# A change to a kernel

A Trainium2 kernel in raw Bass. Each change is traced through the code before it is run; then its result is given, and at the end why.

## The inputs

From the reference program:

~~~python
kernel_name = 'mk_dlrm_tower_d1_rec_r8_b3b4ac'
~~~

The reference program's inputs, by name, type and shape:

~~~text
dense_ctx: float32 [512, 16]
ids: int32 [512, 40]
tbl_0: float32 [1000, 32]
tbl_1: float32 [125000, 32]
tbl_2: float32 [1250, 32]
tbl_3: float32 [1000, 32]
tbl_4: float32 [12500, 32]
tbl_5: float32 [1000, 32]
tbl_6: float32 [125000, 32]
tbl_7: float32 [12500, 32]
tbl_8: float32 [1250, 32]
tbl_9: float32 [125000, 32]
tbl_10: float32 [1250, 32]
tbl_11: float32 [1250, 32]
tbl_12: float32 [1250, 32]
tbl_13: float32 [1000, 32]
tbl_14: float32 [1000, 32]
tbl_15: float32 [12500, 32]
tbl_16: float32 [1250, 32]
tbl_17: float32 [1250, 32]
tbl_18: float32 [1250, 32]
tbl_19: float32 [1250, 32]
tbl_20: float32 [1250, 32]
tbl_21: float32 [12500, 32]
tbl_22: float32 [1250, 32]
tbl_23: float32 [12500, 32]
tbl_24: float32 [1250, 32]
tbl_25: float32 [1000, 32]
tbl_26: float32 [1250, 32]
tbl_27: float32 [1000, 32]
tbl_28: float32 [12500, 32]
tbl_29: float32 [1250, 32]
tbl_30: float32 [125000, 32]
tbl_31: float32 [125000, 32]
tbl_32: float32 [12500, 32]
tbl_33: float32 [1250, 32]
tbl_34: float32 [1250, 32]
tbl_35: float32 [1000, 32]
tbl_36: float32 [1250, 32]
tbl_37: float32 [1000, 32]
tbl_38: float32 [12500, 32]
tbl_39: float32 [1250, 32]
W_top1: float32 [32, 512]
b_top1: float32 [512]
W_top2: float32 [512, 256]
b_top2: float32 [256]
W_top3: float32 [256, 1]
L0_rec_W: float32 [780, 32, 32]
L0_rec_dense_w: float32 [780, 16]
L0_rec_dense_b: float32 [16]
L0_rec_gamma: float32 [16]
L0_rec_beta: float32 [16]
~~~

## The kernel

This version passes the check below.

~~~python
import numpy as np
import concourse.bass as bass
from concourse import mybir
from contextlib import ExitStack
B, F, E, D = 512, 40, 32, 16
CTX = 16
N1, N2 = 512, 256
LN_EPS = 0.001
P = 128
BT = B // P
R = P // E
G = F // R
ROWS_OF = [sum(range(1, j + 1)) for j in range(G)]
NBR = G * (G + 1) // 2
def build(nc, ids, tables, w_nat, w_dense, dense_b, gamma, beta, ctx_in, w1, b1, w2, b2, w3,
          ident_in, sel_in, out):
    fp32, i32 = mybir.dt.float32, mybir.dt.int32
    ALU, ACT, AX = mybir.AluOpType, mybir.ActivationFunctionType, mybir.AxisListType
    with ExitStack() as ctx:
        def sb(name, shape, dt=fp32):
            return ctx.enter_context(nc.sbuf_tensor(name, shape, dt))
        def pb(name, shape, dt=fp32):
            return ctx.enter_context(nc.psum_tensor(name, shape, dt))
        def sem(name):
            return ctx.enter_context(nc.semaphore(name))
        ids_sb = sb("ids_sb", [P, F, BT], i32)
        emb = sb("emb", [P, 2, BT, R, E])
        xT = sb("xT", [P, G, B])
        w_sb = sb("w_sb", [P, 2, G, P])
        wd_sb = sb("wd_sb", [P, NBR * R, D])
        prod = sb("prod", [P, 3, R, B])
        ident = sb("ident", [P, P])
        sel = sb("sel", [P, D])
        hT = sb("hT", [P, B])
        ones = sb("ones", [1, P])
        db_sb = sb("db_sb", [1, D])
        gcol = sb("gcol", [D + CTX, 1])
        bcol = sb("bcol", [D + CTX, 1])
        w1_sb = sb("w1_sb", [D + CTX, N1])
        b1_sb = sb("b1_sb", [P, N1 // P])
        w2_sb = sb("w2_sb", [P, N1 // P, N2])
        b2_sb = sb("b2_sb", [P, N2 // P])
        w3_sb = sb("w3_sb", [P, N2 // P])
        h_sb = sb("h_sb", [P, BT, D])
        sq = sb("sq", [P, BT, D])
        stat = sb("stat", [P, 4, BT])
        eps = sb("eps", [P, 1])
        warm = sb("warm", [P, 1])
        cat = sb("cat", [P, BT, D + CTX])
        catT = sb("catT", [D + CTX, B])
        a1 = sb("a1", [P, N1 // P, B])
        a2 = sb("a2", [P, N2 // P, B])
        y_sb = sb("y_sb", [1, B])
        t_ps = [pb(f"t_ps{i}", [P, 2, B]) for i in range(2)]
        hT_ps = pb("hT_ps", [P, B])
        x_ps = pb("x_ps", [P, B])
        m_ps = [pb(f"m_ps{i}", [P, B]) for i in range(2)]
        ids_in = sem("ids_in")
        gathered = [sem(f"gathered{j}") for j in range(G)]
        w_in = [sem(f"w_in{i}") for i in range(2)]
        consts_in = sem("consts_in")
        memset_done = sem("memset_done")
        x_turned = sem("x_turned")
        x_kept = sem("x_kept")
        t_ready = sem("t_ready")
        prod_ready = sem("prod_ready")
        summed = sem("summed")
        top_in = sem("top_in")
        h_copied = sem("h_copied")
        hb_ready = sem("hb_ready")
        ln = sem("ln")
        std_ready = sem("std_ready")
        cat_ready = sem("cat_ready")
        cat_turned = sem("cat_turned")
        catT_ready = sem("catT_ready")
        l1_ready = sem("l1_ready")
        a1_ready = sem("a1_ready")
        l2_ready = sem("l2_ready")
        a2_ready = sem("a2_ready")
        y_ready = sem("y_ready")
        y_kept = sem("y_kept")
        stored = sem("stored")
        block = ctx.enter_context(nc.Block())
        steps = [(J, I) for J in range(G) for I in range(J + 1)]
        width = {s: R if s[1] < s[0] else R - 1 for s in steps}
        NH = 2 * len(steps)
        @block.sync
        def _(sp):
            sp.dma_start(ids_sb[:], ids).then_inc(ids_in, 16)
            sp.dma_start(ident[:], ident_in).then_inc(consts_in, 16)
            for j in range(R):
                sp.dma_start(wd_sb[j * E:(j + 1) * E].rearrange("p k d -> p (k d)"),
                             w_dense[j:j + 1, :].to_broadcast([E, NBR * R * D])).then_inc(consts_in, 16)
            for J in range(G):
                if J >= 2:
                    sp.wait_ge(t_ready, 2 * ROWS_OF[J - 1])
                sp.dma_start(w_sb[:, J % 2, 0:J + 1, :],
                             w_nat[:, ROWS_OF[J] * P:(ROWS_OF[J] + J + 1) * P]
                             .rearrange("p (i c) -> p i c", c=P)).then_inc(w_in[J % 2], 16)
                if J == 1:
                    sp.wait_ge(memset_done, 1)
                    for dst, src in ((sel[:], sel_in), (db_sb[:], dense_b), (gcol[0:D], gamma),
                                     (bcol[0:D], beta), (w1_sb[:], w1), (b1_sb[:], b1),
                                     (w2_sb[:], w2.rearrange("(k p) n -> p k n", p=P)), (b2_sb[:], b2),
                                     (w3_sb[:], w3),
                                     (cat[:, :, D:], ctx_in.rearrange("(t p) c -> p t c", p=P))):
                        sp.dma_start(dst, src).then_inc(top_in, 16)
            sp.wait_ge(y_kept, 1)
            sp.dma_start(out, y_sb[:]).then_inc(stored, 16)
            sp.wait_ge(stored, 16)
        CONSTS1 = 16 * (1 + R)
        CONSTS = 16 * 10
        @block.gpsimd
        def _(pool):
            pool.wait_ge(ids_in, 16)
            for J in range(G):
                if J >= 2:
                    pool.wait_ge(x_turned, J - 1)
                for t in range(BT):
                    for r in range(R):
                        f = J * R + r
                        pool.indirect_dma_start(
                            emb[:, J % 2, t, r, :], None, tables[f],
                            bass.IndirectOffsetOnAxis(ap=ids_sb[:, f, t:t + 1], axis=0),
                        ).then_inc(gathered[J], 16)
        @block.scalar
        def _(act):
            act.wait_ge(memset_done, 1)
            act.activation(warm[:], eps[:], ACT.Sqrt)
            for J in range(G):
                act.wait_ge(x_turned, J + 1)
                act.activation(xT[:, J, :], x_ps[:], ACT.Copy).then_inc(x_kept, 1)
            act.wait_ge(summed, len(steps))
            for c in range(2):
                act.activation(hT[c * E:c * E + D, :], hT_ps[c * E:c * E + D, :], ACT.Copy).then_inc(h_copied, 1)
            act.wait_ge(ln, 4)
            act.activation(stat[:, 2, :], stat[:, 1, :], ACT.Sqrt, bias=eps[:], scale=1.0 / D).then_inc(std_ready, 1)
            act.wait_ge(cat_turned, 1)
            act.wait_ge(top_in, CONSTS)
            act.activation(catT[:], x_ps[0:D + CTX, :], ACT.Identity, bias=bcol[:], scale=gcol[:]).then_inc(catT_ready, 1)
            for c in range(N1 // P):
                act.wait_ge(l1_ready, c + 1)
                act.activation(a1[:, c, :], m_ps[c % 2][:], ACT.Relu, bias=b1_sb[:, c:c + 1]).then_inc(a1_ready, 1)
            for c in range(N2 // P):
                act.wait_ge(l2_ready, c + 1)
                act.activation(a2[:, c, :], m_ps[c % 2][:], ACT.Relu, bias=b2_sb[:, c:c + 1]).then_inc(a2_ready, 1)
            act.wait_ge(y_ready, 1)
            act.activation(y_sb[:], x_ps[0:1, :], ACT.Copy).then_inc(y_kept, 1)
        @block.vector
        def _(dve):
            dve.memset(hT[:], 0.0)
            dve.memset(ones[:], 1.0)
            dve.memset(gcol[:], 1.0)
            dve.memset(bcol[:], 0.0)
            dve.memset(eps[:], LN_EPS).then_inc(memset_done, 1)
            h = 0
            for s, (J, I) in enumerate(steps):
                for half in range(2):
                    n = min(2, width[J, I] - 2 * half)
                    dve.wait_ge(t_ready, h + 1)
                    if half == 0 and I == 0:
                        dve.wait_ge(x_kept, J + 1)
                    if half == 0 and s >= 3:
                        dve.wait_ge(summed, s - 2)
                    dve.tensor_tensor(
                        prod[:, s % 3, 2 * half:2 * half + n, :], t_ps[h % 2][:, 0:n, :],
                        xT[:, J:J + 1, :].to_broadcast([P, n, B]), ALU.mult).then_inc(prod_ready, 1)
                    h += 1
            dve.wait_ge(summed, len(steps))
            for c in range(2, R):
                dve.tensor_copy(hT[c * E:c * E + D, :], hT_ps[c * E:c * E + D, :]).then_inc(h_copied, 1)
            dve.wait_ge(hb_ready, 1)
            hb = m_ps[0][:, 0:BT * D].rearrange("p (t d) -> p t d", d=D)
            dve.tensor_reduce(stat[:, 0, :], hb, AX.X, ALU.add).then_inc(ln, 1)
            dve.wait_ge(ln, 1)
            dve.tensor_scalar(stat[:, 3, :], stat[:, 0, :], 1.0 / D, None, ALU.mult).then_inc(ln, 1)
            dve.wait_ge(ln, 2)
            dve.tensor_tensor(h_sb[:], hb, stat[:, 3, :].unsqueeze(2).to_broadcast([P, BT, D]), ALU.subtract).then_inc(ln, 1)
            dve.wait_ge(ln, 3)
            dve.tensor_tensor(sq[:], h_sb[:], h_sb[:], ALU.mult).then_inc(cat_ready, 1)
            dve.wait_ge(cat_ready, 1)
            dve.tensor_reduce(stat[:, 1, :], sq[:], AX.X, ALU.add).then_inc(ln, 1)
            dve.wait_ge(std_ready, 1)
            dve.reciprocal(stat[:, 0, :], stat[:, 2, :]).then_inc(ln, 1)
            dve.wait_ge(ln, 5)
            dve.tensor_tensor(cat[:, :, 0:D], h_sb[:], stat[:, 0, :].unsqueeze(2).to_broadcast([P, BT, D]), ALU.mult).then_inc(cat_ready, 1)
        @block.tensor
        def _(pe):
            h = 0
            opened = set()
            def reduce_step(s):
                J, I = steps[s]
                pe.wait_ge(prod_ready, 2 * (s + 1))
                for q in range(width[J, I]):
                    final = (s == len(steps) - 1) if q < R - 1 else (s == len(steps) - 2)
                    last = pe.matmul(hT_ps[q * E:q * E + D, :], wd_sb[:, s * R + q, :], prod[:, s % 3, q, :],
                                     start=q not in opened, stop=final)
                    opened.add(q)
                last.then_inc(summed, 1)
            pe.wait_ge(consts_in, CONSTS1)
            for s, (J, I) in enumerate(steps):
                if I == 0:
                    pe.wait_ge(gathered[J], 16 * R * BT)
                    if J >= 1:
                        pe.wait_ge(x_kept, J)
                    for t in range(BT):
                        last = pe.transpose(x_ps[:, t * P:(t + 1) * P],
                                            emb[:, J % 2, t, :, :].rearrange("p r e -> p (r e)"), ident[:])
                    last.then_inc(x_turned, 1)
                    pe.wait_ge(x_kept, J + 1)
                    pe.wait_ge(w_in[J % 2], 16 * (J // 2 + 1))
                for half in range(2):
                    n = min(2, width[J, I] - 2 * half)
                    if h >= 2:
                        pe.wait_ge(prod_ready, h - 1)
                    for k in range(n):
                        q = 2 * half + k
                        last = pe.matmul(t_ps[h % 2][:, k, :], w_sb[q * E:(q + 1) * E, J % 2, I, :],
                                         xT[q * E:(q + 1) * E, I, :], start=True, stop=True)
                    last.then_inc(t_ready, 1)
                    h += 1
                if s >= 1:
                    reduce_step(s - 1)
            reduce_step(len(steps) - 1)
            pe.wait_ge(h_copied, R)
            pe.wait_ge(top_in, CONSTS)
            for t in range(BT):
                o = m_ps[0][:, t * D:(t + 1) * D]
                pe.matmul(o, hT[:, t * P:(t + 1) * P], sel[:], start=True, stop=False)
                last = pe.matmul(o, ones[:], db_sb[:], start=False, stop=True)
            last.then_inc(hb_ready, 1)
            pe.wait_ge(cat_ready, 2)
            for t in range(BT):
                last = pe.transpose(x_ps[0:D + CTX, t * P:(t + 1) * P], cat[:, t, :], ident[:])
            last.then_inc(cat_turned, 1)
            pe.wait_ge(catT_ready, 1)
            for c in range(N1 // P):
                if c >= 2:
                    pe.wait_ge(a1_ready, c - 1)
                pe.matmul(m_ps[c % 2][:], w1_sb[:, c * P:(c + 1) * P], catT[:], start=True, stop=True).then_inc(l1_ready, 1)
            pe.wait_ge(a1_ready, N1 // P)
            for c in range(N2 // P):
                for k in range(N1 // P):
                    last = pe.matmul(m_ps[c % 2][:], w2_sb[:, k, c * P:(c + 1) * P], a1[:, k, :],
                                     start=k == 0, stop=k == N1 // P - 1)
                last.then_inc(l2_ready, 1)
            for k in range(N2 // P):
                pe.wait_ge(a2_ready, k + 1)
                last = pe.matmul(x_ps[0:1, :], w3_sb[:, k:k + 1], a2[:, k, :], start=k == 0, stop=k == N2 // P - 1)
            last.then_inc(y_ready, 1)
def kernel(**inputs):
    import concourse.bacc as bacc
    from concourse.bass_utils import run_bass_kernel_spmd
    a = {k: np.ascontiguousarray(v) for k, v in inputs.items()}
    arrays = {}
    arrays["ids"] = np.ascontiguousarray(a["ids"].reshape(BT, P, F).transpose(1, 2, 0).astype(np.int32, copy=False))
    for f in range(F):
        arrays[f"tbl_{f}"] = a[f"tbl_{f}"]
    pair = np.full((F, F), -1)
    pair[np.triu_indices(F, 1)] = np.arange(F * (F - 1) // 2)
    w_nat = np.zeros((R, E, NBR, R, E), a["L0_rec_W"].dtype)
    w_dense = np.zeros((R, NBR, R, D), a["L0_rec_dense_w"].dtype)
    for J in range(G):
        for I in range(J + 1):
            for q in range(R):
                for r in range(R):
                    p = pair[I * R + q, J * R + r]
                    if p >= 0:
                        w_nat[q, :, ROWS_OF[J] + I, r, :] = a["L0_rec_W"][p]
                        w_dense[r, ROWS_OF[J] + I, q, :] = a["L0_rec_dense_w"][p]
    arrays["w_nat"] = w_nat.reshape(P, NBR * P)
    arrays["w_dense"] = w_dense.reshape(R, NBR * R * D)
    arrays["dense_b"] = a["L0_rec_dense_b"].reshape(1, D)
    arrays["gamma"] = a["L0_rec_gamma"].reshape(D, 1)
    arrays["beta"] = a["L0_rec_beta"].reshape(D, 1)
    arrays["ctx_in"] = a["dense_ctx"]
    arrays["w1"] = a["W_top1"]
    arrays["b1"] = np.ascontiguousarray(a["b_top1"].reshape(N1 // P, P).T)
    arrays["w2"] = a["W_top2"]
    arrays["b2"] = np.ascontiguousarray(a["b_top2"].reshape(N2 // P, P).T)
    arrays["w3"] = np.ascontiguousarray(a["W_top3"].reshape(N2 // P, P).T)
    arrays["ident_in"] = np.eye(P, dtype=np.float32)
    arrays["sel_in"] = np.concatenate([np.eye(E, D, dtype=np.float32)] * R, axis=0)
    nc = bacc.Bacc("TRN2", target_bir_lowering=False, num_devices=1)
    ap = {n: nc.dram_tensor(n, v.shape, mybir.dt.from_np(v.dtype), kind="ExternalInput").ap() for n, v in arrays.items()}
    out = nc.dram_tensor("out", (B, 1), mybir.dt.float32, kind="ExternalOutput").ap()
    tables = [ap.pop(f"tbl_{f}") for f in range(F)]
    build(nc, tables=tables, out=out.rearrange("b o -> o b"), **ap)
    r = run_bass_kernel_spmd(nc, [arrays], core_ids=[0])
    return r.results[0]["out"]
~~~

## The check

Each version is built for the chip and then run in the instruction-level simulator with its race detector on. The run must end, and the outputs must be finite and agree with the reference within bounds. A version can fail by a data race, a semaphore race, a deadlock, NaN or inf, wrong values, a read of memory that it has not written, or a refusal by the build. The simulator fills memory that was never written with NaN and refuses most reads of bytes that still belong to an earlier tile. The race detector takes semaphore waits and drains, with what follows from them, as order. Queue order serves between TensorE's matmuls and transposes, except in the row-tile case below; on another engine it does not order a compute instruction's write after an earlier compute instruction's read, whatever the distance. It also counts as data races, when nothing orders them, two engines on one PSUM bank and 32-partition quadrant, reads included; two matmuls from different row tiles of one tiling mode into one bank and quadrant; and two Pool instructions in which different Q7 cores both read or both write the same 16 partitions, the cores being counted from each operand's start partition. A wait on an engine's compute instruction covers its earlier compute instructions. Most reads of SBUF or PSUM bytes last written under another tensor's name are refused, padding included.

## Change 1, to the kernel above

~~~diff
--- before.py
+++ after.py
@@ -12,9 +12,15 @@
 G = F // R
 ROWS_OF = [sum(range(1, j + 1)) for j in range(G)]
 NBR = G * (G + 1) // 2
+HALVES = 2
+BH = B // HALVES
+TH = BH // P
+CR = 5
+NC = NBR // CR
+HIGH_BITS = 0xFFFFF000
 def build(nc, ids, tables, w_nat, w_dense, dense_b, gamma, beta, ctx_in, w1, b1, w2, b2, w3,
-          ident_in, sel_in, out):
-    fp32, i32 = mybir.dt.float32, mybir.dt.int32
+          ident_in, sel_in, w_parts, out):
+    fp32, f32r, i32, u32 = mybir.dt.float32, mybir.dt.float32r, mybir.dt.int32, mybir.dt.uint32
     ALU, ACT, AX = mybir.AluOpType, mybir.ActivationFunctionType, mybir.AxisListType
     with ExitStack() as ctx:
         def sb(name, shape, dt=fp32):
@@ -23,52 +29,69 @@
             return ctx.enter_context(nc.psum_tensor(name, shape, dt))
         def sem(name):
             return ctx.enter_context(nc.semaphore(name))
+        w_stack = sb("w_stack", [P, R, NBR, P], f32r)
+        x_stack = sb("x_stack", [P, G, R, BH], f32r)
+        xT = sb("xT", [P, 3, BH])
+        emb = sb("emb", [P, 3, TH, R, E])
+        emb_parts = sb("emb_parts", [P, 2, TH, R, 2, 2 * E])
+        wd_sb = sb("wd_sb", [P, NBR * R, D])
+        prod = sb("prod", [P, 3, R, BH])
         ids_sb = sb("ids_sb", [P, F, BT], i32)
-        emb = sb("emb", [P, 2, BT, R, E])
-        xT = sb("xT", [P, G, B])
-        w_sb = sb("w_sb", [P, 2, G, P])
-        wd_sb = sb("wd_sb", [P, NBR * R, D])
-        prod = sb("prod", [P, 3, R, B])
         ident = sb("ident", [P, P])
+        early = sb("early", [P, 4 * CR * P])
+        w_low = early[:, 0:2 * CR * P].rearrange("p (u c) -> p u c", u=2)
+        w_high = early[:, 2 * CR * P:].rearrange("p (u c) -> p u c", u=2)
+        w2_sb = early[:, 0:N1 // P * N2].rearrange("p (k n) -> p k n", n=N2)
+        a1 = early[:, N1 // P * N2:N1 // P * (N2 + BH)].rearrange("p (k b) -> p k b", b=BH)
+        a2 = early[:, N1 // P * (N2 + BH):].rearrange("p (k b) -> p k b", b=BH)
+        w1_sb = sb("w1_sb", [D + CTX, N1])
         sel = sb("sel", [P, D])
-        hT = sb("hT", [P, B])
+        hT = sb("hT", [P, BH])
         ones = sb("ones", [1, P])
         db_sb = sb("db_sb", [1, D])
         gcol = sb("gcol", [D + CTX, 1])
         bcol = sb("bcol", [D + CTX, 1])
-        w1_sb = sb("w1_sb", [D + CTX, N1])
         b1_sb = sb("b1_sb", [P, N1 // P])
-        w2_sb = sb("w2_sb", [P, N1 // P, N2])
         b2_sb = sb("b2_sb", [P, N2 // P])
         w3_sb = sb("w3_sb", [P, N2 // P])
-        h_sb = sb("h_sb", [P, BT, D])
-        sq = sb("sq", [P, BT, D])
-        stat = sb("stat", [P, 4, BT])
+        h_sb = sb("h_sb", [P, TH, D])
+        sq = sb("sq", [P, TH, D])
+        total = sb("total", [P, TH])
+        mean = sb("mean", [P, TH])
+        var = sb("var", [P, TH])
+        std = sb("std", [P, TH])
+        rstd = sb("rstd", [P, TH])
         eps = sb("eps", [P, 1])
         warm = sb("warm", [P, 1])
         cat = sb("cat", [P, BT, D + CTX])
-        catT = sb("catT", [D + CTX, B])
-        a1 = sb("a1", [P, N1 // P, B])
-        a2 = sb("a2", [P, N2 // P, B])
-        y_sb = sb("y_sb", [1, B])
-        t_ps = [pb(f"t_ps{i}", [P, 2, B]) for i in range(2)]
-        hT_ps = pb("hT_ps", [P, B])
-        x_ps = pb("x_ps", [P, B])
-        m_ps = [pb(f"m_ps{i}", [P, B]) for i in range(2)]
+        catT = sb("catT", [D + CTX, BH])
+        y_sb = sb("y_sb", [1, BH])
+        t_ps = [pb(f"t_ps{i}", [P, R, BH]) for i in range(2)]
+        hT_ps = pb("hT_ps", [P, HALVES, BH])
+        x_ps = [pb(f"x_ps{i}", [P, 2, BH]) for i in range(2)]
+        top_ps = pb("top_ps", [P, 2, BH])
         ids_in = sem("ids_in")
-        gathered = [sem(f"gathered{j}") for j in range(G)]
+        gathered = [sem(f"gathered{g}") for g in range(HALVES * G)]
         w_in = [sem(f"w_in{i}") for i in range(2)]
+        w_split = sem("w_split")
+        w_stored = [sem(f"w_stored{i}") for i in range(2)]
+        w_stacked = [sem(f"w_stacked{c}") for c in range(NC)]
         consts_in = sem("consts_in")
+        top_in = sem("top_in")
         memset_done = sem("memset_done")
+        high_ready = sem("high_ready")
+        w_high_ready = sem("w_high_ready")
+        x_split = sem("x_split")
+        x_doubled = sem("x_doubled")
         x_turned = sem("x_turned")
         x_kept = sem("x_kept")
         t_ready = sem("t_ready")
         prod_ready = sem("prod_ready")
         summed = sem("summed")
-        top_in = sem("top_in")
         h_copied = sem("h_copied")
         hb_ready = sem("hb_ready")
         ln = sem("ln")
+        var_ready = sem("var_ready")
         std_ready = sem("std_ready")
         cat_ready = sem("cat_ready")
         cat_turned = sem("cat_turned")
@@ -81,173 +104,299 @@
         y_kept = sem("y_kept")
         stored = sem("stored")
         block = ctx.enter_context(nc.Block())
-        steps = [(J, I) for J in range(G) for I in range(J + 1)]
-        width = {s: R if s[1] < s[0] else R - 1 for s in steps}
-        NH = 2 * len(steps)
+        NG = HALVES * G
+        NS = HALVES * NBR
+        FILLS = R // 2 + 1
+        CONSTS = 16 * (1 + R)
+        TOP = 16 * 10
+        def blocks(I, J):
+            return R if I < J else R - 1
+        def top_stage(half, J):
+            return J - 1 if half == 1 and 1 <= J <= TOP_STAGES else None
+        TOP_STAGES = 5
         @block.sync
         def _(sp):
             sp.dma_start(ids_sb[:], ids).then_inc(ids_in, 16)
+            def load(c):
+                if c >= 2:
+                    sp.wait_ge(w_stored[c % 2], 32 * (c // 2))
+                sp.dma_start(w_low[:, c % 2, :], w_nat[:, c * CR * P:(c + 1) * CR * P]).then_inc(w_in[c % 2], 16)
+            def store(c):
+                sp.wait_ge(w_split, c + 1)
+                cols = slice(c * CR * P, (c + 1) * CR * P)
+                sp.dma_start(w_parts[0, :, cols], w_high[:, c % 2, :]).then_inc(w_stored[c % 2], 16)
+                sp.dma_start(w_parts[1, :, cols], w_low[:, c % 2, :]).then_inc(w_stored[c % 2], 16)
+            def stack(c):
+                sp.wait_ge(w_stored[c % 2], 32 * (c // 2 + 1))
+                for slot in range(4):
+                    src = w_parts[slot // 2, :, c * CR * P:(c + 1) * CR * P]
+                    sp.dma_start(w_stack[slot * E:(slot + 1) * E, :, c * CR:(c + 1) * CR, :].bitcast(fp32)
+                                 .rearrange("e q k c -> e q (k c)"),
+                                 src.rearrange("(q e) c -> e q c", e=E)).then_inc(w_stacked[c], 16)
+            load(0)
+            load(1)
             sp.dma_start(ident[:], ident_in).then_inc(consts_in, 16)
-            for j in range(R):
-                sp.dma_start(wd_sb[j * E:(j + 1) * E].rearrange("p k d -> p (k d)"),
-                             w_dense[j:j + 1, :].to_broadcast([E, NBR * R * D])).then_inc(consts_in, 16)
-            for J in range(G):
-                if J >= 2:
-                    sp.wait_ge(t_ready, 2 * ROWS_OF[J - 1])
-                sp.dma_start(w_sb[:, J % 2, 0:J + 1, :],
-                             w_nat[:, ROWS_OF[J] * P:(ROWS_OF[J] + J + 1) * P]
-                             .rearrange("p (i c) -> p i c", c=P)).then_inc(w_in[J % 2], 16)
-                if J == 1:
-                    sp.wait_ge(memset_done, 1)
-                    for dst, src in ((sel[:], sel_in), (db_sb[:], dense_b), (gcol[0:D], gamma),
-                                     (bcol[0:D], beta), (w1_sb[:], w1), (b1_sb[:], b1),
-                                     (w2_sb[:], w2.rearrange("(k p) n -> p k n", p=P)), (b2_sb[:], b2),
-                                     (w3_sb[:], w3),
-                                     (cat[:, :, D:], ctx_in.rearrange("(t p) c -> p t c", p=P))):
-                        sp.dma_start(dst, src).then_inc(top_in, 16)
-            sp.wait_ge(y_kept, 1)
-            sp.dma_start(out, y_sb[:]).then_inc(stored, 16)
-            sp.wait_ge(stored, 16)
-        CONSTS1 = 16 * (1 + R)
-        CONSTS = 16 * 10
+            for c in range(NC):
+                store(c)
+                stack(c)
+                if c + 2 < NC:
+                    load(c + 2)
+                if c == 0:
+                    for j in range(R):
+                        sp.dma_start(wd_sb[j * E:(j + 1) * E].rearrange("p k d -> p (k d)"),
+                                     w_dense[j:j + 1, :].to_broadcast([E, NBR * R * D])).then_inc(consts_in, 16)
+            sp.wait_ge(memset_done, 1)
+            for c in (NC - 2, NC - 1):
+                sp.wait_ge(w_stored[c % 2], 32 * (c // 2 + 1))
+            for dst, src in ((sel[:], sel_in), (db_sb[:], dense_b), (gcol[0:D], gamma),
+                             (bcol[0:D], beta), (w1_sb[:], w1), (b1_sb[:], b1),
+                             (w2_sb, w2.rearrange("(k p) n -> p k n", p=P)), (b2_sb[:], b2),
+                             (w3_sb[:], w3),
+                             (cat[:, :, D:], ctx_in.rearrange("(t p) c -> p t c", p=P))):
+                sp.dma_start(dst, src).then_inc(top_in, 16)
+            for half in range(HALVES):
+                sp.wait_ge(y_kept, half + 1)
+                sp.dma_start(out[:, half * BH:(half + 1) * BH], y_sb[:]).then_inc(stored, 16)
+            sp.wait_ge(stored, 16 * HALVES)
         @block.gpsimd
         def _(pool):
             pool.wait_ge(ids_in, 16)
-            for J in range(G):
-                if J >= 2:
-                    pool.wait_ge(x_turned, J - 1)
-                for t in range(BT):
+            for g in range(NG):
+                half, J = divmod(g, G)
+                if g >= 3:
+                    pool.wait_ge(x_split, g - 2)
+                    pool.wait_ge(x_turned, FILLS * (g - 2))
+                for t in range(TH):
                     for r in range(R):
                         f = J * R + r
                         pool.indirect_dma_start(
-                            emb[:, J % 2, t, r, :], None, tables[f],
-                            bass.IndirectOffsetOnAxis(ap=ids_sb[:, f, t:t + 1], axis=0),
-                        ).then_inc(gathered[J], 16)
+                            emb[:, g % 3, t, r, :], None, tables[f],
+                            bass.IndirectOffsetOnAxis(ap=ids_sb[:, f, half * TH + t:half * TH + t + 1], axis=0),
+                        ).then_inc(gathered[g], 16)
         @block.scalar
         def _(act):
+            def double_group(g):
+                act.wait_ge(x_split, g + 1)
+                if g >= 2:
+                    act.wait_ge(x_turned, FILLS * (g - 1))
+                act.activation(emb_parts[:, g % 2, :, :, 1, :], emb_parts[:, g % 2, :, :, 0, :],
+                               ACT.Copy).then_inc(x_doubled, 1)
+            def keep_group(g):
+                J = g % G
+                for k in range(FILLS):
+                    n = FILLS * g + k
+                    act.wait_ge(x_turned, n + 1)
+                    if k < FILLS - 1:
+                        act.activation(x_stack[:, J, 2 * k:2 * k + 2, :], x_ps[n % 2][:], ACT.Copy).then_inc(x_kept, 1)
+                    else:
+                        if g >= 3:
+                            act.wait_ge(prod_ready, NBR * ((g - 3) // G) + ROWS_OF[(g - 3) % G] + (g - 3) % G + 1)
+                        act.activation(xT[:, g % 3, :], x_ps[n % 2][:, 0, :], ACT.Copy).then_inc(x_kept, 1)
+            def top(half, stage):
+                if stage == 0:
+                    act.wait_ge(summed, NBR * (half + 1))
+                    for c in range(2):
+                        act.activation(hT[c * E:c * E + D, :], hT_ps[c * E:c * E + D, half, :],
+                                       ACT.Copy).then_inc(h_copied, 1)
+                if stage == 1:
+                    act.wait_ge(var_ready, half + 1)
+                    act.activation(std[:], var[:], ACT.Sqrt, bias=eps[:], scale=1.0 / D).then_inc(std_ready, 1)
+                if stage == 2:
+                    act.wait_ge(cat_turned, half + 1)
+                    if half == 0:
+                        act.wait_ge(top_in, TOP)
+                    act.activation(catT[:], top_ps[0:D + CTX, 1, :], ACT.Identity, bias=bcol[:],
+                                   scale=gcol[:]).then_inc(catT_ready, 1)
+                if stage == 3:
+                    for c in range(N1 // P):
+                        act.wait_ge(l1_ready, N1 // P * half + c + 1)
+                        act.activation(a1[:, c, :], top_ps[:, c % 2, :], ACT.Relu, bias=b1_sb[:, c:c + 1]).then_inc(a1_ready, 1)
+                if stage == 4:
+                    for c in range(N2 // P):
+                        act.wait_ge(l2_ready, N2 // P * half + c + 1)
+                        act.activation(a2[:, c, :], top_ps[:, c % 2, :], ACT.Relu, bias=b2_sb[:, c:c + 1]).then_inc(a2_ready, 1)
+                    act.wait_ge(y_ready, half + 1)
+                    if half == 1:
+                        act.wait_ge(stored, 16)
+                    act.activation(y_sb[:], top_ps[0:1, 0, :], ACT.Copy).then_inc(y_kept, 1)
             act.wait_ge(memset_done, 1)
             act.activation(warm[:], eps[:], ACT.Sqrt)
-            for J in range(G):
-                act.wait_ge(x_turned, J + 1)
-                act.activation(xT[:, J, :], x_ps[:], ACT.Copy).then_inc(x_kept, 1)
-            act.wait_ge(summed, len(steps))
-            for c in range(2):
-                act.activation(hT[c * E:c * E + D, :], hT_ps[c * E:c * E + D, :], ACT.Copy).then_inc(h_copied, 1)
-            act.wait_ge(ln, 4)
-            act.activation(stat[:, 2, :], stat[:, 1, :], ACT.Sqrt, bias=eps[:], scale=1.0 / D).then_inc(std_ready, 1)
-            act.wait_ge(cat_turned, 1)
-            act.wait_ge(top_in, CONSTS)
-            act.activation(catT[:], x_ps[0:D + CTX, :], ACT.Identity, bias=bcol[:], scale=gcol[:]).then_inc(catT_ready, 1)
-            for c in range(N1 // P):
-                act.wait_ge(l1_ready, c + 1)
-                act.activation(a1[:, c, :], m_ps[c % 2][:], ACT.Relu, bias=b1_sb[:, c:c + 1]).then_inc(a1_ready, 1)
-            for c in range(N2 // P):
-                act.wait_ge(l2_ready, c + 1)
-                act.activation(a2[:, c, :], m_ps[c % 2][:], ACT.Relu, bias=b2_sb[:, c:c + 1]).then_inc(a2_ready, 1)
-            act.wait_ge(y_ready, 1)
-            act.activation(y_sb[:], x_ps[0:1, :], ACT.Copy).then_inc(y_kept, 1)
+            for g in range(NG):
+                half, J = divmod(g, G)
+                double_group(g)
+                keep_group(g)
+                if top_stage(half, J - 1) is not None:
+                    top(0, top_stage(half, J - 1))
+            for stage in range(TOP_STAGES):
+                top(1, stage)
         @block.vector
         def _(dve):
+            def split_chunk(c):
+                dve.wait_ge(w_in[c % 2], 16 * (c // 2 + 1))
+                if c >= 2:
+                    dve.wait_ge(w_stored[c % 2], 32 * (c // 2))
+                dve.tensor_scalar(w_high[:, c % 2, :].bitcast(u32), w_low[:, c % 2, :].bitcast(u32),
+                                  HIGH_BITS, None, ALU.bitwise_and).then_inc(w_high_ready, 1)
+                dve.wait_ge(w_high_ready, c + 1)
+                dve.tensor_tensor(w_low[:, c % 2, :], w_low[:, c % 2, :], w_high[:, c % 2, :],
+                                  ALU.subtract).then_inc(w_split, 1)
+            def split_group(g):
+                dve.wait_ge(gathered[g], 16 * R * TH)
+                if g >= 2:
+                    dve.wait_ge(x_turned, FILLS * (g - 1))
+                x = emb[:, g % 3].rearrange("p t r e -> p (t r) e")
+                parts = emb_parts[:, g % 2, :, :, 0, :].rearrange("p t r (s e) -> p (t r) s e", e=E)
+                dve.tensor_scalar(parts[:, :, 0, :].bitcast(u32), x.bitcast(u32), HIGH_BITS, None,
+                                  ALU.bitwise_and).then_inc(high_ready, 1)
+                dve.wait_ge(high_ready, g + 1)
+                dve.tensor_tensor(parts[:, :, 1, :], x, parts[:, :, 0, :], ALU.subtract).then_inc(x_split, 1)
+            def top(half, stage):
+                if stage == 0:
+                    dve.wait_ge(summed, NBR * (half + 1))
+                    for c in range(2, R):
+                        dve.tensor_copy(hT[c * E:c * E + D, :], hT_ps[c * E:c * E + D, half, :]).then_inc(h_copied, 1)
+                if stage == 1:
+                    hb = top_ps[:, 0, 0:TH * D].rearrange("p (t d) -> p t d", d=D)
+                    dve.wait_ge(hb_ready, half + 1)
+                    dve.tensor_reduce(total[:], hb, AX.X, ALU.add).then_inc(ln, 1)
+                    dve.wait_ge(ln, 5 * half + 1)
+                    dve.tensor_scalar(mean[:], total[:], 1.0 / D, None, ALU.mult).then_inc(ln, 1)
+                    dve.wait_ge(ln, 5 * half + 2)
+                    dve.tensor_tensor(h_sb[:], hb, mean[:].unsqueeze(2).to_broadcast([P, TH, D]),
+                                      ALU.subtract).then_inc(ln, 1)
+                    dve.wait_ge(ln, 5 * half + 3)
+                    dve.tensor_tensor(sq[:], h_sb[:], h_sb[:], ALU.mult).then_inc(ln, 1)
+                    dve.wait_ge(ln, 5 * half + 4)
+                    dve.tensor_reduce(var[:], sq[:], AX.X, ALU.add).then_inc(var_ready, 1)
+                    dve.wait_ge(std_ready, half + 1)
+                    dve.reciprocal(rstd[:], std[:]).then_inc(ln, 1)
+                    dve.wait_ge(ln, 5 * half + 5)
+                    dve.tensor_tensor(cat[:, half * TH:(half + 1) * TH, 0:D], h_sb[:],
+                                      rstd[:].unsqueeze(2).to_broadcast([P, TH, D]), ALU.mult).then_inc(cat_ready, 1)
             dve.memset(hT[:], 0.0)
             dve.memset(ones[:], 1.0)
             dve.memset(gcol[:], 1.0)
             dve.memset(bcol[:], 0.0)
             dve.memset(eps[:], LN_EPS).then_inc(memset_done, 1)
-            h = 0
-            for s, (J, I) in enumerate(steps):
-                for half in range(2):
-                    n = min(2, width[J, I] - 2 * half)
-                    dve.wait_ge(t_ready, h + 1)
-                    if half == 0 and I == 0:
-                        dve.wait_ge(x_kept, J + 1)
-                    if half == 0 and s >= 3:
+            chunk = 0
+            while chunk < 3:
+                split_chunk(chunk)
+                chunk += 1
+            split_group(0)
+            s = 0
+            for g in range(NG):
+                half, J = divmod(g, G)
+                for I in range(J + 1):
+                    if I == J and g + 1 < NG:
+                        split_group(g + 1)
+                    dve.wait_ge(t_ready, s + 1)
+                    if I == 0:
+                        dve.wait_ge(x_kept, FILLS * (g + 1))
+                    if s >= 3:
                         dve.wait_ge(summed, s - 2)
-                    dve.tensor_tensor(
-                        prod[:, s % 3, 2 * half:2 * half + n, :], t_ps[h % 2][:, 0:n, :],
-                        xT[:, J:J + 1, :].to_broadcast([P, n, B]), ALU.mult).then_inc(prod_ready, 1)
-                    h += 1
-            dve.wait_ge(summed, len(steps))
-            for c in range(2, R):
-                dve.tensor_copy(hT[c * E:c * E + D, :], hT_ps[c * E:c * E + D, :]).then_inc(h_copied, 1)
-            dve.wait_ge(hb_ready, 1)
-            hb = m_ps[0][:, 0:BT * D].rearrange("p (t d) -> p t d", d=D)
-            dve.tensor_reduce(stat[:, 0, :], hb, AX.X, ALU.add).then_inc(ln, 1)
-            dve.wait_ge(ln, 1)
-            dve.tensor_scalar(stat[:, 3, :], stat[:, 0, :], 1.0 / D, None, ALU.mult).then_inc(ln, 1)
-            dve.wait_ge(ln, 2)
-            dve.tensor_tensor(h_sb[:], hb, stat[:, 3, :].unsqueeze(2).to_broadcast([P, BT, D]), ALU.subtract).then_inc(ln, 1)
-            dve.wait_ge(ln, 3)
-            dve.tensor_tensor(sq[:], h_sb[:], h_sb[:], ALU.mult).then_inc(cat_ready, 1)
-            dve.wait_ge(cat_ready, 1)
-            dve.tensor_reduce(stat[:, 1, :], sq[:], AX.X, ALU.add).then_inc(ln, 1)
-            dve.wait_ge(std_ready, 1)
-            dve.reciprocal(stat[:, 0, :], stat[:, 2, :]).then_inc(ln, 1)
-            dve.wait_ge(ln, 5)
-            dve.tensor_tensor(cat[:, :, 0:D], h_sb[:], stat[:, 0, :].unsqueeze(2).to_broadcast([P, BT, D]), ALU.mult).then_inc(cat_ready, 1)
+                    n = blocks(I, J)
+                    dve.tensor_tensor(prod[:, s % 3, 0:n, :], t_ps[s % 2][:, 0:n, :],
+                                      xT[:, g % 3:g % 3 + 1, :].to_broadcast([P, n, BH]), ALU.mult).then_inc(prod_ready, 1)
+                    s += 1
+                for _ in range(2):
+                    if chunk < NC:
+                        split_chunk(chunk)
+                        chunk += 1
+                if top_stage(half, J) is not None:
+                    top(0, top_stage(half, J))
+            for stage in range(TOP_STAGES):
+                top(1, stage)
         @block.tensor
         def _(pe):
-            h = 0
-            opened = set()
-            def reduce_step(s):
-                J, I = steps[s]
-                pe.wait_ge(prod_ready, 2 * (s + 1))
-                for q in range(width[J, I]):
-                    final = (s == len(steps) - 1) if q < R - 1 else (s == len(steps) - 2)
-                    last = pe.matmul(hT_ps[q * E:q * E + D, :], wd_sb[:, s * R + q, :], prod[:, s % 3, q, :],
-                                     start=q not in opened, stop=final)
-                    opened.add(q)
+            def turn_group(g):
+                pe.wait_ge(x_split, g + 1)
+                pe.wait_ge(x_doubled, g + 1)
+                if g == 0:
+                    pe.wait_ge(consts_in, CONSTS)
+                for k in range(FILLS):
+                    n = FILLS * g + k
+                    if n >= 2:
+                        pe.wait_ge(x_kept, n - 1)
+                    for t in range(TH):
+                        cols = slice(t * P, (t + 1) * P)
+                        if k < FILLS - 1:
+                            for r in range(2):
+                                last = pe.transpose(x_ps[n % 2][:, r, cols],
+                                                    emb_parts[:, g % 2, t, 2 * k + r].rearrange("p s e -> p (s e)"),
+                                                    ident[:])
+                        else:
+                            last = pe.transpose(x_ps[n % 2][:, 0, cols],
+                                                emb[:, g % 3, t].rearrange("p r e -> p (r e)"), ident[:])
+                    last.then_inc(x_turned, 1)
+            def sum_step(s):
+                half, row = divmod(s, NBR)
+                pe.wait_ge(prod_ready, s + 1)
+                J = max(j for j in range(G) if ROWS_OF[j] <= row)
+                for q in range(blocks(row - ROWS_OF[J], J)):
+                    final = row == (NBR - 1 if q < R - 1 else NBR - 2)
+                    last = pe.matmul(hT_ps[q * E:q * E + D, half, :], wd_sb[:, row * R + q, :], prod[:, s % 3, q, :],
+                                     start=row == (0 if q < R - 1 else 1), stop=final)
                 last.then_inc(summed, 1)
-            pe.wait_ge(consts_in, CONSTS1)
-            for s, (J, I) in enumerate(steps):
-                if I == 0:
-                    pe.wait_ge(gathered[J], 16 * R * BT)
-                    if J >= 1:
-                        pe.wait_ge(x_kept, J)
-                    for t in range(BT):
-                        last = pe.transpose(x_ps[:, t * P:(t + 1) * P],
-                                            emb[:, J % 2, t, :, :].rearrange("p r e -> p (r e)"), ident[:])
-                    last.then_inc(x_turned, 1)
-                    pe.wait_ge(x_kept, J + 1)
-                    pe.wait_ge(w_in[J % 2], 16 * (J // 2 + 1))
-                for half in range(2):
-                    n = min(2, width[J, I] - 2 * half)
-                    if h >= 2:
-                        pe.wait_ge(prod_ready, h - 1)
-                    for k in range(n):
-                        q = 2 * half + k
-                        last = pe.matmul(t_ps[h % 2][:, k, :], w_sb[q * E:(q + 1) * E, J % 2, I, :],
-                                         xT[q * E:(q + 1) * E, I, :], start=True, stop=True)
+            def top(half, stage):
+                if stage == 0:
+                    if half == 0:
+                        pe.wait_ge(top_in, TOP)
+                    pe.wait_ge(h_copied, R * (half + 1))
+                    for t in range(TH):
+                        o = top_ps[:, 0, t * D:(t + 1) * D]
+                        pe.matmul(o, hT[:, t * P:(t + 1) * P], sel[:], start=True, stop=False)
+                        last = pe.matmul(o, ones[:], db_sb[:], start=False, stop=True)
+                    last.then_inc(hb_ready, 1)
+                if stage == 2:
+                    pe.wait_ge(cat_ready, half + 1)
+                    for t in range(TH):
+                        last = pe.transpose(top_ps[0:D + CTX, 1, t * P:(t + 1) * P], cat[:, half * TH + t, :], ident[:])
+                    last.then_inc(cat_turned, 1)
+                if stage == 3:
+                    pe.wait_ge(catT_ready, half + 1)
+                    for c in range(N1 // P):
+                        if c >= 2:
+                            pe.wait_ge(a1_ready, N1 // P * half + c - 1)
+                        pe.matmul(top_ps[:, c % 2, :], w1_sb[:, c * P:(c + 1) * P], catT[:], start=True,
+                                  stop=True).then_inc(l1_ready, 1)
+                if stage == 4:
+                    pe.wait_ge(a1_ready, N1 // P * (half + 1))
+                    for c in range(N2 // P):
+                        for k in range(N1 // P):
+                            last = pe.matmul(top_ps[:, c % 2, :], w2_sb[:, k, c * P:(c + 1) * P], a1[:, k, :],
+                                             start=k == 0, stop=k == N1 // P - 1)
+                        last.then_inc(l2_ready, 1)
+                    pe.wait_ge(a2_ready, N2 // P * (half + 1))
+                    for k in range(N2 // P):
+                        last = pe.matmul(top_ps[0:1, 0, :], w3_sb[:, k:k + 1], a2[:, k, :], start=k == 0,
+                                         stop=k == N2 // P - 1)
+                    last.then_inc(y_ready, 1)
+            turn_group(0)
+            s = 0
+            for g in range(NG):
+                half, J = divmod(g, G)
+                for I in range(J + 1):
+                    if I == J and g + 1 < NG:
+                        turn_group(g + 1)
+                    row = ROWS_OF[J] + I
+                    if half == 0 and row % CR == 0:
+                        pe.wait_ge(w_stacked[row // CR], 64)
+                    if I == 0:
+                        pe.wait_ge(x_kept, FILLS * (g + 1))
+                    if s >= 2:
+                        pe.wait_ge(prod_ready, s - 1)
+                    for q in range(blocks(I, J)):
+                        last = pe.matmul(t_ps[s % 2][:, q, :], w_stack[:, q, row, :], x_stack[:, I, q, :],
+                                         start=True, stop=True)
                     last.then_inc(t_ready, 1)
-                    h += 1
-                if s >= 1:
-                    reduce_step(s - 1)
-            reduce_step(len(steps) - 1)
-            pe.wait_ge(h_copied, R)
-            pe.wait_ge(top_in, CONSTS)
-            for t in range(BT):
-                o = m_ps[0][:, t * D:(t + 1) * D]
-                pe.matmul(o, hT[:, t * P:(t + 1) * P], sel[:], start=True, stop=False)
-                last = pe.matmul(o, ones[:], db_sb[:], start=False, stop=True)
-            last.then_inc(hb_ready, 1)
-            pe.wait_ge(cat_ready, 2)
-            for t in range(BT):
-                last = pe.transpose(x_ps[0:D + CTX, t * P:(t + 1) * P], cat[:, t, :], ident[:])
-            last.then_inc(cat_turned, 1)
-            pe.wait_ge(catT_ready, 1)
-            for c in range(N1 // P):
-                if c >= 2:
-                    pe.wait_ge(a1_ready, c - 1)
-                pe.matmul(m_ps[c % 2][:], w1_sb[:, c * P:(c + 1) * P], catT[:], start=True, stop=True).then_inc(l1_ready, 1)
-            pe.wait_ge(a1_ready, N1 // P)
-            for c in range(N2 // P):
-                for k in range(N1 // P):
-                    last = pe.matmul(m_ps[c % 2][:], w2_sb[:, k, c * P:(c + 1) * P], a1[:, k, :],
-                                     start=k == 0, stop=k == N1 // P - 1)
-                last.then_inc(l2_ready, 1)
-            for k in range(N2 // P):
-                pe.wait_ge(a2_ready, k + 1)
-                last = pe.matmul(x_ps[0:1, :], w3_sb[:, k:k + 1], a2[:, k, :], start=k == 0, stop=k == N2 // P - 1)
-            last.then_inc(y_ready, 1)
+                    if s >= 1:
+                        sum_step(s - 1)
+                    s += 1
+                if top_stage(half, J) is not None:
+                    top(0, top_stage(half, J))
+            sum_step(NS - 1)
+            for stage in range(TOP_STAGES):
+                top(1, stage)
 def kernel(**inputs):
     import concourse.bacc as bacc
     from concourse.bass_utils import run_bass_kernel_spmd
@@ -285,6 +434,7 @@
     ap = {n: nc.dram_tensor(n, v.shape, mybir.dt.from_np(v.dtype), kind="ExternalInput").ap() for n, v in arrays.items()}
     out = nc.dram_tensor("out", (B, 1), mybir.dt.float32, kind="ExternalOutput").ap()
     tables = [ap.pop(f"tbl_{f}") for f in range(F)]
-    build(nc, tables=tables, out=out.rearrange("b o -> o b"), **ap)
+    w_parts = nc.dram_tensor("w_parts", (2, P, NBR * P), mybir.dt.float32, kind="Internal").ap()
+    build(nc, tables=tables, w_parts=w_parts, out=out.rearrange("b o -> o b"), **ap)
     r = run_bass_kernel_spmd(nc, [arrays], core_ids=[0])
     return r.results[0]["out"]
~~~

### Trace

1. Hunks in order.
 - Constants: HALVES=2, BH=256, TH=2, CR=5, NC=11, HIGH_BITS. `build` gains `w_parts`.
 - SBUF: new float32r `w_stack` and `x_stack`; `xT` and `emb` get three slots; `emb_parts` is new. `early` holds `w_low`/`w_high`, later `w2_sb`/`a1`/`a2`.
 - PSUM: `t_ps` 2x[P,4,256], `hT_ps` [P,2,256], `x_ps` 2x[P,2,256], `top_ps` [P,2,256].
 - Semaphores: gathered for 20 groups, w_split, w_stored, w_stacked, x_split, x_doubled, var_ready and others.
 - sync: weight chunks are loaded, split, stored to DRAM and restacked; constants follow; the output goes in two stores.
 - gpsimd: gathers per half and group, ring of three.
 - scalar, vector, tensor: a loop over 20 groups, with the top layers of half 0 interleaved into half 1.
 - `kernel`: an internal DRAM tensor `w_parts`.

2. Does SBUF fit? Bytes per partition: w_stack 112640, x_stack 40960, xT 3072, emb 3072, emb_parts 8192, wd_sb 14080, prod 12288, ids 640, ident 512, early 10240, w1 2048. These make 207744. Then sel 64, hT 1024, ones 512, db 64, gcol/bcol 8, b1/b2/w3 32, h_sb/sq 256, five statistics 40, eps/warm 8, cat 512, catT 1024, y_sb 1024 add 4568. The total is 212312 against about 208 KiB. Padding the twelve small tensors to 32 bytes adds 296, giving 212608, which still fits. The Trainium skill gives about 208 KiB as usable on its SBUF page.

3. Does PSUM fit? `t_ps` takes 4 banks, `hT_ps` 1, `x_ps` 2, `top_ps` 1: exactly 8. Each matmul writes 256 fp32 columns, at most half a bank, and none straddles a bank.

4. Are the `early` views inside the tensor? It has 2560 elements: w_low 0-1279, w_high 1280-2559; w2_sb 0-1023, a1 1024-2047, a2 2048-2559. All share one tensor name. The w2 load comes after `sp.wait_ge(w_stored[c % 2], 32 * (c // 2 + 1))` for c=9 and 10, so the old reads are done.

5. Does the split algebra hold? `w_stack` slots are high, high, low, low (`slot // 2`); the turned `emb_parts` rows are high, low, high, low. One K=128 contraction yields all four products. The float32r loads go through `.bitcast(fp32)`, so the DMA does no cast. Whether the builder wants a rounding producer for such an operand is not printed, and the Trainium skill does not say.

6. Does the weight pipeline stall? DVE splits chunks 0-2 first; chunk 2 needs load(2), which waits for `w_stored[0]` >= 32, from store(0) after w_split 1. That resolves. Afterwards two chunks follow each group, so by the end of g=3 all 11 are split, while g=3 needs rows 6-9, chunk 1. g=4 reaches row 14, chunk 2. No cycle. A parity of `w_stored` has only one chunk's two stores outstanding, so 32, 64 and so on are unambiguous.

7. Ring reuse. `x_ps` fill n waits for x_kept n-1, so fill n-2 was read. `xT` slot g%3 waits for prod_ready of group g-3: for g=12, 0+45+9+1=55, correct. `emb_parts` slot g%2 waits for `FILLS * (g - 1)`, the last transpose of group g-2; that transpose had waited for x_doubled, so ACT's read is covered too. `x_stack[:, 0]` in keep_group(10): ACT waits for the transposes of turn_group(10), issued at g=9, I=9, after the steps reading I=0 to 8. Covered by that completion.

8. `hT_ps` now holds both halves in one bank, `hT_ps[q * E:q * E + D, half, :]`. First, accumulation: half 0 ends at s=54 and half 1 starts at s=55, so a start cannot clear an unfinished sum. That part closes.

9. Next question: may another engine read half 0 while PE accumulates half 1? The readers are ACT (`hT_ps[c * E:c * E + D, half, :]`, quadrants 0 and 1) and DVE (quadrants 2 and 3), at stage 0 of `top(0, ...)`. Their own wait is `wait_ge(summed, NBR * (half + 1))` = 55, satisfied by sum_step(54).
 PE order around there:
 - g=10: turn_group(11), step 55 matmuls, sum_step(54).
 - g=11, I=0: step 56 matmuls, sum_step(55).
 - g=11, I=1: turn_group(12), step 57 matmuls with t_ready 58, sum_step(56).
 - then `top(0, 0)`, which waits for h_copied 4.
 sum_step(55) and sum_step(56) write columns 256-511 of the same bank before PE's wait for the copies.

10. ACT side: `top_stage(half, J - 1)` gives 0 at J=2, g=12, so the copies follow keep_group(12). Its last x_turned wait is FILLS*12+2+1 = 39, from turn_group(12). That covers sum_step(55), issued earlier, but not sum_step(56), issued later. Its prod_ready wait is only 55. Nothing makes sum_step(56) wait for h_copied: its wait is prod_ready 57, which DVE's step 56 product meets.
 sum_step(56) is row 1, J=1, I=0, with four blocks, so it writes quadrants 0 to 3. The ACT read of quadrants 0 and 1 and this PE write are unordered in both directions.

11. DVE side: at s=57 it waits for t_ready 58 and summed 55, then runs the step 57 product, then the copies. t_ready 58 is attached to a matmul issued before sum_step(56), so the DVE copies of quadrants 2 and 3 are unordered with it as well. A wait for summed 57 would be needed to cover it; none stands there. Columns are disjoint, but the bank and quadrant are the same. The PSUM page of the Trainium skill says a matmul write and an ACT or DVE read on one bank and quadrant collide even at disjoint columns, and the check counts this as a race.

12. Remaining places. In half 1 the final copies wait for summed 110, after all sums. `top_ps` passes between engines by hb_ready, cat_ready, cat_turned, catT_ready, l1_ready and the rest in a chain. `y_sb` for half 1 waits for stored 16. The `ln` counts run 1-5 and 6-10.

13. Weighing: space and slot reuse hold, and no deadlock was found. The one open builder point is float32r loaded by a bitcast DMA. The clear fault is sum_step(56) against the stage 0 copies of `hT_ps`, present whatever the schedule because no semaphore relates them. The forecast is a data race on a PSUM bank.

Verdict before the run: it fails with a data race (chance of passing: 8 in 100).

### Result

The version failed with a data race.

~~~text
PsumBankConflict: PSUM bank conflict (core 0): Activation READ(hT_ps) and the earlier PE WRITE(hT_ps) both use PSUM bank 4, partitions 0-31, and nothing orders them: the earlier instruction is PE instruction #564 and engine Activation is only synchronized with PE instructions through #560.
Prior Instruction I-2248 :  PE Matmult wait:S[prod_ready]>=57 out=[dt.float32@hT_ps_set+256:[[512, 16], [1, 256]]] in=[dt.float32@prod_set+2048:[[3072, 128], [1, 256]], dt.float32@wd_sb_set+64:[[3520, 128], [1, 16]]] start_tensor_calc=False stop_tensor_calc=False tile_size=(128, 32) tile_position=(0, 0) 
Current Instruction I-831 : ACT Activation wait:S[summed]>=55 out=[dt.float32@hT_set:[[256, 16], [1, 256]]] in=[dt.float32@hT_ps_set:[[512, 16], [1, 256]], 0, 1, 0] func=ActivationFunctionType.Copy  update:S[h_copied]++1
~~~

## Trying a fix

Step 10 found it: the ACT copy, waiting `summed` >= 55, races sum_step(56), the Matmult with `prod_ready` >= 57, in bank 4, partitions 0-31. Step 11 gives DVE's twin. `top_ps`, which step 12 passed, repeats the slip: PE writes one half-bank while ACT reads the other.

~~~diff
--- before.py
+++ after.py
@@ -195,5 +195,5 @@
             def top(half, stage):
                 if stage == 0:
-                    act.wait_ge(summed, NBR * (half + 1))
+                    act.wait_ge(summed, min(NBR * (half + 1) + 2, NS))
                     for c in range(2):
                         act.activation(hT[c * E:c * E + D, :], hT_ps[c * E:c * E + D, half, :],
@@ -253,5 +253,5 @@
             def top(half, stage):
                 if stage == 0:
-                    dve.wait_ge(summed, NBR * (half + 1))
+                    dve.wait_ge(summed, min(NBR * (half + 1) + 2, NS))
                     for c in range(2, R):
                         dve.tensor_copy(hT[c * E:c * E + D, :], hT_ps[c * E:c * E + D, half, :]).then_inc(h_copied, 1)
@@ -356,6 +356,6 @@
                     pe.wait_ge(catT_ready, half + 1)
                     for c in range(N1 // P):
-                        if c >= 2:
-                            pe.wait_ge(a1_ready, N1 // P * half + c - 1)
+                        if c >= 1:
+                            pe.wait_ge(a1_ready, N1 // P * half + c)
                         pe.matmul(top_ps[:, c % 2, :], w1_sb[:, c * P:(c + 1) * P], catT[:], start=True,
                                   stop=True).then_inc(l1_ready, 1)
@@ -363,4 +363,6 @@
                     pe.wait_ge(a1_ready, N1 // P * (half + 1))
                     for c in range(N2 // P):
+                        if c >= 1:
+                            pe.wait_ge(a2_ready, N2 // P * half + c)
                         for k in range(N1 // P):
                             last = pe.matmul(top_ps[:, c % 2, :], w2_sb[:, k, c * P:(c + 1) * P], a1[:, k, :],
~~~

For half 0 the copies wait for `summed` 57, which sum_step(56) supplies before PE waits for `h_copied` 4; sum_step(57) follows that wait. For half 1 the count is 110, all sums. DVE has already issued product 56, so no cycle forms. In stages 3 and 4 each write of `top_ps` now follows ACT's last read. The remaining risk is a hidden fault later in the run, in the float32r precision or in another handover. Chance of passing: 85 in 100.

The patched version passed the check.

The pass confirms that the four hunks together satisfy the check. No run tested the `top_ps` waits alone, and the patched version was not run on a chip. The patch cures the fault and gives up the overlap of PE's next matmul in stages 3 and 4 with ACT's Relu. Running stage 0 one group earlier would instead put PE's `h_copied` wait before `sum_step(55)`.

## Why change 1 failed

Two engines must be ordered on a PSUM bank and quadrant even where their columns are disjoint. A chip would be harmed if the accesses overlap: the PSUM page of the Trainium skill says that a matmul write and a ScalarE read there collide.

In the first kernel `hT_ps` held one sum, and the final `wait_ge(summed, len(steps))` kept reads after every write to that bank. `m_ps[0]` and `m_ps[1]` were a bank each, so `if c >= 2` sufficed there. With both columns of `top_ps` in one bank, the wait has to cover the read just before.

The trace in hindsight. The forecast of a data race was right. Steps 9 and 10 decided it.

Step 12 is false where it says "`top_ps` passes between engines by hb_ready, cat_ready, cat_turned, catT_ready, l1_ready and the rest in a chain". In the failing version's stage 3 the wait stands under `if c >= 2`, so matmul c=1 writes the bank while ACT may read c=0. Stage 4 has no wait between c=0 and c=1. This is a further bank conflict by the code, which no run reported. The patched version removes it with waits on `a1_ready` and `a2_ready` from c=1 on.

Step 3 is inexact where it says "Each matmul writes 256 fp32 columns": the stage 0 matmuls into `top_ps` write D = 16 columns each. Its conclusion, that none straddles a bank, holds.

The result shows that the build accepted the float32r loads of step 5 and the space of step 2.

To carry over. When a change puts two halves of a pipeline, or two buffers used in turn, into one PSUM bank, check every access to the first against those that another engine makes to the second, reads against reads included, by bank and quadrant rather than by column. Check also that a wait added between them does not block work that must come before the signal it waits for.
